# A change to a kernel

A Trainium2 kernel in raw Bass. Each change is traced through the code before it is run; then its result is given, and at the end why.

## The inputs

From the reference program:

~~~python
kernel_name = 'mk_adaln_d2_jaxref_r8_42ce68'
~~~

The reference program's inputs, by name, type and shape:

~~~text
L0_attn_x: float32 [2, 1024, 128]
L0_attn_W_rvk: float32 [384, 128]
L0_attn_W_out: float32 [128, 128]
L0_attn_time_decay: float32 [128]
L0_attn_time_first: float32 [128]
L0_ffn_Wr: float32 [128, 8]
L0_ffn_br: float32 [8]
L0_ffn_W1: float32 [8, 128, 512]
L0_ffn_b1: float32 [8, 512]
L0_ffn_W2: float32 [8, 512, 128]
L0_ffn_b2: float32 [8, 128]
L0_c: float32 [2, 128]
L0_wmod: float32 [128, 768]
L1_attn_time_maa_x: float32 [1, 1, 128]
L1_attn_time_maa_w: float32 [1, 1, 128]
L1_attn_time_maa_k: float32 [1, 1, 128]
L1_attn_time_maa_v: float32 [1, 1, 128]
L1_attn_time_maa_r: float32 [1, 1, 128]
L1_attn_time_maa_g: float32 [1, 1, 128]
L1_attn_maa_w1: float32 [128, 160]
L1_attn_maa_w2: float32 [5, 32, 128]
L1_attn_time_decay: float32 [1, 1, 128]
L1_attn_td_w1: float32 [128, 64]
L1_attn_td_w2: float32 [64, 128]
L1_attn_u: float32 [16, 8]
L1_attn_Wr: float32 [128, 128]
L1_attn_Wk: float32 [128, 128]
L1_attn_Wv: float32 [128, 128]
L1_attn_Wg: float32 [128, 128]
L1_attn_Wo: float32 [128, 128]
L1_attn_ln_g: float32 [128]
L1_attn_ln_b: float32 [128]
L1_ffn_W1: float32 [8, 512, 128]
L1_ffn_W2: float32 [8, 128, 512]
L1_ffn_Wr: float32 [8, 128]
L1_c: float32 [2, 128]
L1_wmod: float32 [128, 768]
~~~

## The kernel

This version passes the check below. Parts that the changes do not touch are left out, as marked.

~~~python
from contextlib import ExitStack
import numpy as np
import concourse.bass as bass
from concourse import mybir
F32 = mybir.dt.float32
F32R = mybir.dt.float32r
I32 = mybir.dt.int32
ALU = mybir.AluOpType
ACT = mybir.ActivationFunctionType
AX_X = mybir.AxisListType.X
P = 128
NB = 2
T = 1024
N = NB * T
BLK = 512
NBLK = N // BLK
BPB = T // BLK
NT = T // P
NE = 8
FH = 512
NC = FH // P
HALVES = 2 * NB
TOPK = 2
NQ = (TOPK * T + NE * (P - 1)) // P
# ... lines 25 to 27 left out
XG, WR, YR, HID = 8, 6, 8, 2
# ... lines 29 to 31 left out
HK = 8
EMIX = 32
EDEC = 64
LN_EPS = 1e-5
# ... lines 36 to 43 left out
NCOL = 16
MIXES = ("w", "k", "v", "r", "g")
SLOTS = BPB * HK
KVR_PAIR = ((0, 1, 3), (2, 0, 1))
TABLE = ("gelu_and_others", "silu_and_others")
EXP = ("natural_log_exp_and_others", "exp_and_others")
LOG = "natural_log_exp_and_others"
# ... lines 51 to 74 stand in the diff
    for _ in parts:
        pass
def merged(order, **streams):
    for parts in streams.values():
        next(parts, None)
    for item in order.split():
        for _ in range(int(item[1:] or 1)):
# ... lines 82 to 95 left out
def program(nc, x_d, wrvk_d, wout0_d, cols_d, wmod_d, wp_d, b1_d, b2_d, br_d, wr_d,
# ... lines 97 to 99 left out
    with ExitStack() as ctx:
        def sb(name, shape, dt=F32):
            return ctx.enter_context(nc.sbuf_tensor(name, shape, dt))
        def sem(name):
            return ctx.enter_context(nc.semaphore(name))
        x = sb("x", [P, N])
        H = sb("H", [P, NB, T + 1])
        w_ring = sb("w_ring", [P, WR, 2 * FH])
        xg = sb("xg", [P, XG, P])
        xs = sb("xs", [P, 2, GRP * P])
        hid = sb("hid", [P, HID, NC * P])
        ys = sb("ys", [P, YR, P])
        htok = sb("htok", [P, NT, P])
        v_hi = sb("v_hi", [P, T], F32R)
        v_lo = sb("v_lo", [P, T], F32R)
        sel = sb("sel", [P, HK, P], F32R)
# ... lines 116 to 122 stand in the diff
        cond = sb("cond", [P, 2 * NB])
        one_c = sb("one_c", [P, 2, 2, NB])
        gate = sb("gate", [P, 2, 2, NB])
        wdec = sb("wdec", [P, 1])
        b1 = sb("b1", [P, NE * NC])
        b2 = sb("b2", [P, P])
        br = sb("br", [P, NE])
        wr = sb("wr", [P, 2, NE])
        maaw1 = sb("maaw1", [P, 5 * EMIX])
        maaw2 = sb("maaw2", [P, P])
        maaw2g = sb("maaw2g", [EMIX, P])
        tdw1 = sb("tdw1", [P, EDEC])
        tdw2 = sb("tdw2", [EDEC, P])
        wproj = sb("wproj", [P, 5, P])
        consts = sb("consts", [P, 11, P])
        ident = consts[:, 9, :]
# ... lines 139 to 147 stand in the diff
        earlier = sb("earlier", [P, P])
        tile0 = sb("tile0", [P, NE * NT])
        fills = sb("fills", [P, NT])
        row1 = sb("row1", [P, TOPK * NT])
        small = sb("small", [P, 12, NT])
        sm3 = sb("sm3", [P, 5, NT, NE])
        taken = sb("taken", [P, 3, NE, NT])
# ... lines 155 to 175 left out
        at = [0]
        def blk(ap, i):
            return ap[:, i * BLK:(i + 1) * BLK]
        def view(width):
            a = arena[:, at[0]:at[0] + width]
            at[0] += width
            return a
        xc, sq = [None] * NB, [None] * NB
        xc[0], sq[0], xc[1], sq[1] = view(T), view(T), view(T), view(T)
        ln_end = at[0]
# ... lines 186 to 189 left out
        sel_raw = A0[1]["bb"][:, 0:HK * P].rearrange("p (j n) -> p j n", n=P)
        at[0] = ln_end
# ... lines 192 to 195 left out
        A1.append(A1[0] | {"G": xc[1]})
        y0, xx = [view(T), sq[1]], [view(T), late["xx"]]
        mixA, mixB, td1 = [view(T), late["mixA"]], [view(T), late["mixB"]], [view(T), late["td1"]]
        xf = [[view(T), view(T)], [late["xf0"], late["xf1"]]]
        yy = [xx[0], xf[0][1]]
        kv = [blk(mixA[0], i) for i in range(2)]
        prod = [blk(mixB[0], 0), blk(mixB[0], 1), blk(td1[0], 0)]
        S = [view(BLK + 1), view(BLK + 1)]
        PP = ctx.enter_context(nc.psum_tensor("PP", [P, 8, BLK], F32))
        def per_batch(name):
            return [sem(f"{name}{b}") for b in range(NB)]
        s_x = [sem(f"x_loaded{i}") for i in range(NBLK)]
# ... lines 208 to 213 stand in the diff
        s_mean, s_xc, s_sq = per_batch("ln_mean"), per_batch("ln_centred"), per_batch("ln_squared")
        s_var, s_dg, s_rs = per_batch("ln_var"), per_batch("ln_inverse_on_diagonal"), per_batch("ln_inverse_spread")
        s_h = per_batch("ln_h")
        s_xup = per_batch("x_updated")
        s_kvr = per_batch("attn0_products")
        s_ev0 = list(zip(per_batch("attn0_k_evacuated"), per_batch("attn0_v_evacuated"), per_batch("attn0_r_evacuated")))
        s_pp, s_arg = per_batch("attn0_running_max"), per_batch("attn0_exp_args")
# ... lines 221 to 224 left out
        s_logit, s_lev, s_lexp = sem("logits"), sem("logits_shifted"), sem("logits_exp")
        s_hps, s_htok, s_hrow = sem("h_turned"), sem("h_turned_copied"), sem("h_rows_stored")
        s_taken, s_rank, s_expert = sem("experts_taken"), sem("ranks_counted"), sem("block_experts")
        s_inrow, s_inv, s_idx = sem("slots_spread"), sem("slots_inverted"), sem("slot_indices")
        s_less, s_src = sem("second_less_first"), sem("slot_sources")
        s_b1q, s_b2q = sem("block_bias1"), sem("block_bias2")
        s_w = [sem(f"expert_loaded{p}") for p in range(WR)]
        s_xg = [sem(f"rows_gathered{p}") for p in range(XG)]
        s_xt, s_xs = sem("rows_turned"), sem("rows_turned_copied")
        s_p1, s_hid, s_p2, s_ys = sem("first_products"), sem("hidden"), sem("second_products"), sem("rows_weighted")
        s_sc = [sem(f"rows_scattered{p}") for p in range(YR)]
        s_yt = [sem(f"rows_of_tokens{k}") for k in range(BPB)]
        s_sum, s_fin = sem("token_sums"), sem("token_sums_turned")
        s_mx, s_mxa, s_mxd = sem("attn1_proj_products"), sem("attn1_act_read"), sem("attn1_dve_read")
        s_xmx, s_xf = sem("attn1_mixed_input"), sem("attn1_mix_ready")
        s_wexp, s_dec, s_G = sem("attn1_decay_rate"), sem("attn1_decay"), sem("attn1_output_gate")
        s_ruk, s_q, s_y0 = sem("attn1_ruk"), sem("attn1_q"), sem("attn1_y0")
# ... lines 242 to 248 stand in the diff
            return H[:, b, 1 + o:1 + o + BLK]
        def ln_bank(l, b, i):
            return PP[:, 4 + i if (l, b) == (0, 1) else 5 - i if (l, b) == (2, 1) else 6 + i, :]
        def side(i):
            return PP[:, 6 + i, :]
        def spread_bank(j):
            return PP[:, 5 if j % 2 else 6, :]
        def sums(h, k):
            return side(k) if h >= NB else turn if h else rest
# ... lines 258 to 268 left out
        NACT = sum(r == "act" for _, r in JOBS)
        NDVE = len(JOBS) - NACT
        def read_count(b, idx, i):
            who = JOBS[idx][1]
            before = sum(r == who for _, r in JOBS[:idx])
            jobs = NACT if who == "act" else NDVE
            return (s_mxa if who == "act" else s_mxd), BPB * (jobs * b + before) + i + 1
        def job(name):
            return [n for n, _ in JOBS].index(name)
# ... lines 278 to 282 left out
        def _(sp):
            sp.dma_start(cols[:], cols_d).then_inc(s_cols, 16)
            for i in range(BPB):
                sp.dma_start(blk(x, i), blk(x_d, i)).then_inc(s_x[i], 16)
            sp.dma_start(consts[:, HK:, :], const_d[:, 2 * HK:, :]).then_inc(s_const, 16)
            sp.dma_start(H[:, 0, 1:1 + 6 * P], wmod_d[:, 0, :]).then_inc(s_mod_in[0], 16)
            sp.dma_start(wrvk[:], wrvk_d).then_inc(s_a0w, 16)
            for i in range(BPB, NBLK):
                sp.dma_start(blk(x, i), blk(x_d, i)).then_inc(s_x[i], 16)
            sp.dma_start(H[:, 1, 1:1 + 6 * P], wmod_d[:, 1, :]).then_inc(s_mod_in[1], 16)
            sp.dma_start(wout0[:], wout0_d).then_inc(s_a0w, 16)
            sp.dma_start(sel_raw, const_d[:, 0:HK, :]).then_inc(s_sel, 16)
            sp.dma_start(consts[:, 0:HK, :], const_d[:, HK:2 * HK, :]).then_inc(s_sel, 16)
            sp.dma_start(b1[:], b1_d).then_inc(s_small, 16)
            sp.wait_ge(s_set, 3)
            sp.dma_start(b2[0:NE, :], b2_d).then_inc(s_small, 16)
            sp.dma_start(br[:], br_d.partition_broadcast(P)).then_inc(s_small, 16)
            sp.dma_start(wr[:], wr_d).then_inc(s_small, 16)
            sp.dma_start(maaw1[:], maaw1_d).then_inc(s_a1w, 16)
            sp.dma_start(maaw2[:], maaw2_d[0:P, :]).then_inc(s_a1w, 16)
            sp.dma_start(maaw2g[:], maaw2_d[P:P + EMIX, :]).then_inc(s_a1w, 16)
            sp.dma_start(tdw1[:], tdw1_d).then_inc(s_a1w, 16)
            sp.dma_start(tdw2[:], tdw2_d).then_inc(s_a1w, 16)
            sp.dma_start(wproj[:], wproj_d).then_inc(s_a1w, 16)
            def load_w(h, q):
                n = NQ * h + q
                if n >= WR:
                    sp.wait_ge(s_p2, n - WR + 1)
                e = sp.value_load(expert[0:1, h % 2, q:q + 1], min_val=0, max_val=2 * NE - 1)
                sp.dma_start(w_ring[:, n % WR, :], wp_d[bass.ds(e, 1)].rearrange("o p n -> p (o n)")).then_inc(s_w[n % WR], 16)
# ... lines 313 to 318 stand in the diff
                    sp.wait_ge(s_sc[p], 16 * ((NQ * (h + 1) - 1 - p) // YR + 1))
                if h:
                    sp.wait_ge(s_fin, BPB * h)
                rows = y_rows[h].rearrange("(r t p) n -> p r t n", r=TOPK, p=P)
                for k in range(BPB):
                    part = slice(4 * k, 4 * k + 4)
                    for r in range(TOPK):
                        sp.dma_start(yt[:, r, part, :], rows[:, r, part, :]).then_inc(s_yt[k], 16)
# ... lines 327 to 331 left out
                    first_w(h + 1)
                rows_of_tokens(h)
                if h in (1, 2):
                    first_w(h + 1)
            for i in range(NBLK):
                sp.wait_ge(s_xup[i // BPB], 3 * BPB + i % BPB + 1)
                sp.dma_start(blk(out_d, i), blk(x, i)).then_inc(s_done, 16)
# ... lines 339 to 355 stand in the diff
                n = NQ * h + q
                if q == 0:
                    pool.wait_ge(s_src, h + 1)
                    pool.wait_ge(s_hrow, 16 * (h + 1))
                if n >= XG:
                    pool.wait_ge(s_xt, n - XG + 1)
# ... lines 362 to 380 left out
            merged(ORDER["POOL"], g=gathers(), s=scatters())
        @block.scalar
        def _(act):
# ... lines 384 to 388 left out
            act.wait_ge(s_cols, 16)
            table(TABLE[1])
            act.activation(cond[:], cols[:, C_COND:C_COND + 2 * NB], ACT.Silu).then_inc(s_silu, 1)
            table(*EXP)
            act.activation(wdec[:], cols[:, C_TD0:C_TD0 + 1], ACT.Exp).then_inc(s_silu, 1)
            def layer_norm(l, b):
# ... lines 395 to 402 stand in the diff
                    act.wait_ge(s_kvr[b], n + 1)
                    act.activation(A["KVR"[n]], pair(KVR_PAIR[b][n]), func).then_inc(s_ev0[b][n], 1)
                yield
                leave(0)
                yield
                leave(1)
# ... lines 409 to 425 left out
            def route(h):
                for k in range(2):
# ... lines 428 to 432 left out
                    act.activation(htok[:, 4 * k:4 * k + 4, :].rearrange("p t n -> p (t n)"), rest, ACT.Copy).then_inc(s_htok, 1)
# ... lines 434 to 441 left out
            def turned(h, g):
                n = NG * h + g
                last = in_group(g)[-1]
                act.wait_ge(s_xt, NQ * h + last + 1)
# ... lines 446 to 449 left out
                act.activation(xs[:, n % 2, 0:width], turn[:, 0:width], ACT.Copy).then_inc(s_xs, 1)
# ... lines 451 to 468 left out
            def weighted(h, q):
# ... lines 470 to 475 left out
                act.activation(ys[:, n % YR, :], PP[:, 2 + n % 2, 0:P], ACT.Copy,
# ... lines 477 to 492 left out
            def decay(b):
                for i in range(BPB):
                    at = blk(A1[b]["dec"], i)
                    act.wait_ge(*read_count(b, job("td2"), i))
                    table(*EXP)
                    act.activation(at, at, ACT.Exp, bias=cols[:, C_TD1:C_TD1 + 1]).then_inc(s_wexp, 1)
                for i in range(BPB):
                    at = blk(A1[b]["dec"], i)
                    act.wait_ge(s_wexp, BPB * b + i + 1)
                    act.activation(at, at, ACT.Exp, scale=-1.0).then_inc(s_dec, 1)
            def attn1_proj(b):
                for idx, (name, reader) in enumerate(JOBS):
                    if reader != "act":
                        continue
                    for i in range(BPB):
# ... lines 508 to 518 left out
                        elif name == "td2":
                            act.activation(blk(A1[b]["dec"], i), src, ACT.Copy).then_inc(s_mxa, 1)
                        elif name == "g":
                            act.activation(blk(A1[b]["G"], i), src, ACT.Copy).then_inc(s_mxa, 1)
                        else:
                            act.activation(blk(A1[b][name.upper()], i), src, ACT.Copy).then_inc(s_mxa, 1)
                    if name == "td2":
                        yield
                        decay(b)
            def output_gate(b):
                yield
                for i in range(BPB):
                    act.wait_ge(*read_count(b, job("g"), i))
                    table(TABLE[1])
                    act.activation(blk(A1[b]["G"], i), blk(A1[b]["G"], i), ACT.Silu).then_inc(s_G, 1)
# ... lines 534 to 541 stand in the diff
                yield from layer_norm(1, b)
                yield from route(b)
                yield from layer_norm(2, b)
                yield from attn1_proj(b)
                yield from output_gate(b)
                yield from group_norm(b)
                yield from layer_norm(3, b)
# ... lines 549 to 551 left out
        def _(pe):
            def modulation():
                for l in range(2):
# ... lines 555 to 557 left out
                    for j in range(6):
                        last = pe.matmul(mod_ps(l)[:, j * NB:(j + 1) * NB], H[:, l, 1 + j * P:1 + (j + 1) * P],
                                         cond[:, l * NB:(l + 1) * NB], start=True, stop=True)
                    last.then_inc(s_modps, 1)
            def layer_norm(l, b):
                k0 = BPB * l
                yield
                if (l, b) == (2, 0):
                    pe.wait_ge(s_h[1], 2 * BPB)
                    pe.wait_ge(s_a1w, 16 * 6)
                if (l, b) == (2, 1):
                    pe.wait_ge(s_hid, NC * NB * NQ)
                    pe.wait_ge(s_ys, NB * NQ)
                    pe.wait_ge(s_xup[0], 3 * BPB)
# ... lines 572 to 592 stand in the diff
                    if n == 0:
                        pe.wait_ge(s_a0w, 16)
                        pe.wait_ge(s_modc, 1)
                        pe.wait_ge(s_h[b], BPB)
                    if n == 1 and b == 0:
                        pe.wait_ge(s_modc, 2)
                    if b and n:
                        pe.wait_ge(s_ev0[0][n - 1], 1)
                    for i in range(BPB):
                        last = pe.matmul(PP[:, 2 * KVR_PAIR[b][n] + i, :], wrvk[:, at0:at0 + P],
                                         h_blk(BPB * b + i), start=True, stop=True)
                    last.then_inc(s_kvr[b], 1)
            def attn0_out(b):
# ... lines 606 to 610 left out
                else:
                    pe.wait_ge(s_h[0], 2 * BPB)
                for i in range(BPB):
                    pe.matmul(side(i), wout0[:], blk(A0[b]["p"], i), start=True, stop=True).then_inc(s_out0[b], 1)
            def route(h):
                F, b = h // NB, h % NB
                yield
# ... lines 618 to 624 stand in the diff
                    pe.wait_ge(s_idx, 1)
                if h == NB:
                    pe.wait_ge(s_h[1], 3 * BPB)
                if h == NB + 1:
                    pe.wait_ge(s_idx, h)
                for n in range(NT):
                    last = pe.matmul(rest[:, n * NE:(n + 1) * NE], H[:, b, 1 + n * P:1 + (n + 1) * P], wr[:, F, :],
                                     start=True, stop=True)
                last.then_inc(s_logit, 1)
                for k in range(2):
# ... lines 635 to 639 left out
                    for n in range(4):
                        at = 1 + (4 * k + n) * P
                        last = pe.transpose(rest[:, n * P:(n + 1) * P], H[:, b, at:at + P], ident)
                    last.then_inc(s_hps, 1)
# ... lines 644 to 647 left out
                pe.matmul(rest[:, 0:NE * NT], ones[:], taken[:, 2].rearrange("p e t -> p (e t)"), start=False, stop=True)
                pe.matmul(rest[:, NE * NT:NE * NT + NE], ones[:], taken[:, 1, :, NT - 1], start=True, stop=True,
                          skip_group_check=True).then_inc(s_rank, 1)
                for k in range(2):
                    yield
                    pe.wait_ge(s_inrow, 2 * h + k + 1)
                    for n in range(NT):
                        i = NT * k + n
                        last = pe.matmul(rest[:, 0:2 * NQ], inrow[b][:, i, :], inblk[:, i].rearrange("p a q -> p (a q)"),
                                         start=(i == 0), stop=(i == TOPK * NT - 1))
                last.then_inc(s_inv, 1)
            def turned(h, g):
# ... lines 660 to 662 left out
                for q in in_group(g):
# ... lines 664 to 666 left out
                    pe.transpose(turn[:, o:o + P], xg[:, m % XG, :], ident).then_inc(s_xt, 1)
            def stage1(h, q):
# ... lines 669 to 675 left out
                for c in range(NC):
                    last = pe.matmul(PP[:, n % 2, c * P:(c + 1) * P], w_ring[:, n % WR, c * P:(c + 1) * P],
                                     xs[:, g % 2, o:o + P], start=True, stop=True)
                last.then_inc(s_p1, 1)
            def stage2(h, q):
# ... lines 681 to 684 left out
                if h < NB:
                    if q == 0:
                        pe.wait_ge(s_b2q, h + 1)
                    pe.matmul(ps, b2q[:, h % 2, q:q + 1].broadcast_to([P, P]), b2[:], start=True, stop=False)
                for c in range(NC):
                    pe.wait_ge(s_hid, NC * n + c + 1)
                    last = pe.matmul(ps, hid[:, n % HID, c * P:(c + 1) * P], w_ring[:, n % WR, FH + c * P:FH + (c + 1) * P],
                                     start=(c == 0 and h >= NB), stop=(c == NC - 1))
                last.then_inc(s_p2, 1)
# ... lines 694 to 716 left out
            def finish(h):
                b = h % NB
                for k in range(BPB):
# ... lines 720 to 731 left out
                    for n in range(BLK // P):
                        last = pe.transpose(sums(h, k)[:, n * P:(n + 1) * P], yt[:, 0, 4 * k + n, :], ident)
                    last.then_inc(s_fin, 1)
            def attn1_proj(b):
                for idx, (name, reader) in enumerate(JOBS):
                    for i in range(BPB):
# ... lines 738 to 744 left out
                        if name in ("mixA", "mixB"):
                            pe.wait_ge(s_xmx, BPB * b + i + 1)
                            lhs, rows = (maaw1[:, 0:P], P) if name == "mixA" else (maaw1[:, P:5 * EMIX], EMIX)
                            src = y0[b]
# ... lines 749 to 767 left out
            def attn1_state(b):
                def bonus(i):
                    pe.wait_ge(s_ruk, BPB * b + i + 1)
                    if i:
                        pe.wait_ge(s_kv, SLOTS * b + HK * i)
                    pe.matmul(side(0), headones, blk(yy[b], i), start=True, stop=True).then_inc(s_q, 1)
                def spread(i, j):
                    n = SLOTS * b + HK * i + j
# ... lines 776 to 782 left out
                def gather(i, j):
                    n = SLOTS * b + HK * i + j
                    pe.wait_ge(s_prod, n + 1)
                    if i and j == 0:
                        pe.wait_ge(s_y, BPB * b + i)
                    pe.matmul(side(1), consts[:, j, :], prod[n % 3], start=(j == 0), stop=(j == HK - 1),
                              skip_group_check=True).then_inc(s_yps, 1)
                def inputs(i):
                    yield (ST_BLOCK * i)
                    bonus(i)
                    for j in range(HK):
                        yield (ST_BLOCK * i + ST_SPREAD + j)
                        spread(i, j)
                def sums(i):
                    for j in range(HK):
# ... lines 798 to 801 left out
                pe.wait_ge(s_mxd, BPB * NDVE * (b + 1))
                if b:
                    pe.wait_ge(s_idx, 3)
                yield from woven(chained(inputs(i) for i in range(BPB)), chained(sums(i) for i in range(BPB)))
            def group_norm(b):
                heads = P // HK
                yield
# ... lines 809 to 821 stand in the diff
                    pe.wait_ge(s_ge, BPB * b + i + 1)
                    for n in range(BLK // P):
                        last = pe.matmul(side(i)[:, n * P:(n + 1) * P], blk(yy[b], i)[:, n * P:(n + 1) * P], ident,
                                         start=True, stop=True)
                    last.then_inc(s_gr, 1)
                yield
                for i in range(BPB):
                    pe.wait_ge(s_yn, BPB * b + i + 1)
                    pe.matmul(side(i), wproj[:, 4, :], blk(y0[b], i), start=True, stop=True).then_inc(s_out1, 1)
# ... lines 831 to 845 left out
            merged(ORDER["PE"], a=batch(0), b=batch(1), m=modulation(), t=all_turned(), f=all_first(), s=all_second(),
                   e=finish(NB))
        @block.vector
        def _(dve):
            chain = [0]
            def link(ins):
                chain[0] += 1
                ins.then_inc(s_chain, 1)
                dve.wait_ge(s_chain, chain[0])
            def col(c):
                return cols[:, c:c + 1]
            def modulation():
                for l in range(2):
# ... lines 859 to 866 left out
                        dve.tensor_scalar(wdec[:], wdec[:], -1.0, None, ALU.mult).then_inc(s_mod, 1)
                    yield
                    link(dve.tensor_scalar(gate_sgn[:, l], ga, 0.0, 2.0, ALU.is_ge, ALU.mult))
                    link(dve.tensor_scalar(gate_sgn[:, l], gate_sgn[:, l], -1.0, None, ALU.add))
                    link(dve.tensor_tensor(gate_abs[:, l], gate_sgn[:, l], ga, ALU.mult))
                    link(dve.scalar_tensor_tensor(gate[:, l], gate_abs[:, l], GATE_FLOOR, gate_sgn[:, l], ALU.max,
                                                  ALU.mult))
# ... lines 874 to 921 stand in the diff
                prev = A["pp"][:, 0:T]
                dve.wait_ge(s_ev0[b][0], 1)
                dve.tensor_tensor_scan(A["pp"][:, 1:T + 1], wdec[:, 0:1].broadcast_to([P, T]), A["K"], NEG_BIG,
                                       ALU.add, ALU.max).then_inc(s_pp[b], 1)
                yield
                dve.wait_ge(s_pp[b], 1)
                dve.scalar_tensor_tensor(A["dE1"], prev, wdec[:, 0:1], A["pp"][:, 1:T + 1], ALU.add,
                                         ALU.subtract).then_inc(s_arg[b], 1)
                yield
                dve.tensor_tensor(A["dE2"], A["K"], A["pp"][:, 1:T + 1], ALU.subtract).then_inc(s_arg[b], 1)
# ... lines 932 to 935 left out
                dve.scalar_tensor_tensor(A["d2"], A["K"], col(C_U0), A["p"], ALU.add, ALU.subtract).then_inc(s_arg[b], 1)
                yield
                dve.tensor_tensor(A["d1"], prev, A["p"], ALU.subtract).then_inc(s_arg[b], 1)
# ... lines 939 to 979 left out
            def attn0_add(b):
                yield
                for i in range(BPB):
                    k = BPB * b + i
                    dve.wait_ge(s_out0[b], i + 1)
                    dve.scalar_tensor_tensor(blk(x, k), side(i), gate[:, 0, 0, b:b + 1], blk(x, k),
                                             ALU.mult, ALU.add).then_inc(s_xup[b], 1)
            def over_experts(k):
                return small[:, k, :].unsqueeze(2).broadcast_to([P, NT, NE])
            def route(h):
# ... lines 990 to 993 left out
                if F == 0:
                    dve.wait_ge(s_small, 16 * 4)
                    dve.tensor_tensor(sm3[:, 0], logits, br[:].unsqueeze(1).broadcast_to([P, NT, NE]), ALU.add).then_inc(s_lev, 1)
# ... lines 997 to 999 left out
                dve.wait_ge(s_const, 16)
                def pick(k, onehot):
                    link(dve.tensor_reduce(small[:, k, :], sm3[:, 0], AX_X, ALU.max))
                    link(dve.tensor_tensor(sm3[:, 2], sm3[:, 0], over_experts(k), ALU.is_equal))
                    link(dve.tensor_tensor(sm3[:, 2], sm3[:, 2], ranks, ALU.mult))
                    link(dve.tensor_reduce(small[:, k + 1, :], sm3[:, 2], AX_X, ALU.max))
                    link(dve.tensor_tensor(sm3[:, onehot], sm3[:, 2], over_experts(k + 1), ALU.is_equal))
# ... lines 1007 to 1012 left out
                dve.tensor_tensor(flat[2], flat[1], flat[0], ALU.subtract).then_inc(s_taken, 1)
                dve.tensor_tensor(small[:, 7, :], small[:, 5, :], small[:, 3, :], ALU.subtract).then_inc(s_less, 1)
# ... lines 1015 to 1017 left out
                link(dve.tensor_tensor(full[:], count.unsqueeze(2).broadcast_to([P, NE, NT]),
                                       fills[:].unsqueeze(1).broadcast_to([P, NE, NT]), ALU.is_gt))
                link(dve.tensor_reduce(blocks[:, 0, :], full[:], AX_X, ALU.add))
                link(dve.tensor_tensor_scan(blocks[:, 1, :], ones[:, 0:NE], blocks[:, 0, :], 0.0, ALU.mult, ALU.add))
                link(dve.tensor_tensor(blocks[:, 2, :], blocks[:, 1, :], blocks[:, 0, :], ALU.subtract))
                link(dve.scalar_tensor_tensor(place[:], blocks[:, 2, :].unsqueeze(2).broadcast_to([P, NE, NT]), float(P),
                                              rest[:, 0:NE * NT].rearrange("p (e t) -> p e t", t=NT), ALU.mult, ALU.add))
                link(dve.tensor_tensor(mine[:], sm3[:, 3:5],
                                       place[:].rearrange("p e t -> p t e").unsqueeze(1).broadcast_to([P, TOPK, NT, NE]), ALU.mult))
                link(dve.tensor_reduce(spot[:, 0].rearrange("p (k t) -> p k t", k=TOPK), mine[:], AX_X, ALU.add))
                link(dve.tensor_scalar(spot[:, 2], spot[:, 0], 0.5 - P / 2, P * ROUND, ALU.add, ALU.add))
                link(dve.scalar_tensor_tensor(spot[:, 3], spot[:, 2], P * ROUND, spot[:, 0], ALU.subtract, ALU.subtract))
                yield
                half = TOPK * NT // 2
                dve.tensor_tensor(ohq[:], blockat[:].unsqueeze(1).broadcast_to([P, TOPK * NT, NQ]),
                                  spot[:, 2].unsqueeze(2).broadcast_to([P, TOPK * NT, NQ]), ALU.is_equal)
# ... lines 1034 to 1037 left out
                dve.tensor_tensor(inblk[:, :, 0, :], ohq[:], row1[:].unsqueeze(2).broadcast_to([P, TOPK * NT, NQ]), ALU.mult)
                gates = small[:, 9:9 + TOPK, :].rearrange("p k t -> p (k t)")
                dve.tensor_tensor(inblk[:, :, 1, :], ohq[:], gates.unsqueeze(2).broadcast_to([P, TOPK * NT, NQ]), ALU.mult)
                dve.tensor_tensor(inrow[b][:, 0:half], upneg[:].unsqueeze(1).broadcast_to([P, half, P]),
                                  spot[:, 3, 0:half].unsqueeze(2).broadcast_to([P, half, P]), ALU.is_equal).then_inc(s_inrow, 1)
                dve.tensor_tensor(inrow[b][:, half:], upneg[:].unsqueeze(1).broadcast_to([P, half, P]),
                                  spot[:, 3, half:].unsqueeze(2).broadcast_to([P, half, P]), ALU.is_equal).then_inc(s_inrow, 1)
                yield
                link(dve.tensor_tensor(over[:], blocks[:, 1, :].unsqueeze(1).broadcast_to([P, NQ, NE]),
                                       upto[:, 0:NQ].unsqueeze(2).broadcast_to([P, NQ, NE]), ALU.is_le))
# ... lines 1048 to 1051 left out
                if F == 0:
                    yield
                    dve.wait_ge(s_small, 16 * 4)
                    dve.tensor_scalar(b2q[:, p, :], who[:, 1, :], pidx[:, 0:1], None, ALU.is_equal).then_inc(s_b2q, 1)
                    dve.wait_ge(s_hrow, 16 * (h + 1))
                    link(dve.tensor_tensor(over[:], upto[:, 0:NE].unsqueeze(1).broadcast_to([P, NQ, NE]),
                                           who[:, 1, :].unsqueeze(2).broadcast_to([P, NQ, NE]), ALU.is_equal))
                    link(dve.tensor_tensor(b1x, over[:].unsqueeze(2).broadcast_to([P, NQ, NC, NE]),
                                           b1[:].rearrange("p (e c) -> p c e", c=NC).unsqueeze(1).broadcast_to([P, NQ, NC, NE]),
# ... lines 1061 to 1066 left out
                link(dve.tensor_scalar(skip[:], rest[:, 0:NQ], 0.0, NOWHERE, ALU.is_equal, ALU.mult))
                dve.tensor_copy(slot_gate[:, p, :], rest[:, NQ:2 * NQ])
                dve.scalar_tensor_tensor(dest[:, p, :], rest[:, 0:NQ], -1.0, skip[:], ALU.add, ALU.add).then_inc(s_idx, 1)
            def finish(h):
# ... lines 1071 to 1076 left out
                for k in range(BPB):
                    yield
                    dve.wait_ge(s_fin, BPB * h + k + 1)
                    at = blk(x, BPB * b + k)
                    dve.scalar_tensor_tensor(at, sums(h, k), gate[:, F, 1, b:b + 1], at, ALU.mult, ALU.add).then_inc(s_xup[b], 1)
            def attn1_proj(b):
                for i in range(BPB):
                    yield
                    h = h_blk(BPB * b + i)
                    hprev = H[:, b, i * BLK:(i + 1) * BLK]
                    dve.wait_ge(s_h[b], BPB * 3)
                    link(dve.tensor_tensor(blk(xx[b], i), hprev, h, ALU.subtract))
                    dve.scalar_tensor_tensor(blk(y0[b], i), blk(xx[b], i), col(C_MAA), h, ALU.mult, ALU.add).then_inc(s_xmx, 1)
                users = [job(n) for n in ("td1", "k", "v", "r", "g")]
                f = 0
                for idx, (name, reader) in enumerate(JOBS):
                    if reader != "dve":
                        continue
                    for i in range(BPB):
                        yield
                        at = blk(xf[b][f % 2], i)
# ... lines 1098 to 1100 left out
                        dve.scalar_tensor_tensor(at, job_bank(b, idx, i), col(C_MAA + 1 + f), blk(xx[b], i), ALU.add,
                                                 ALU.mult).then_inc(s_mxd, 1)
                        dve.wait_ge(*read_count(b, idx, i))
                        dve.tensor_tensor(at, at, h_blk(BPB * b + i), ALU.add).then_inc(s_xf, 1)
                    f += 1
            def attn1_state(b):
                A = A1[b]
                def outer(i, j):
                    n = SLOTS * b + HK * i + j
# ... lines 1110 to 1113 left out
                def state(i, j):
                    n = SLOTS * b + HK * i + j
# ... lines 1116 to 1124 left out
                    dve.tensor_tensor_scan(S[n % 2][:, 1:BLK + 1], blk(A["dec"], i), kv[n % 2], start, ALU.mult,
                                           ALU.add).then_inc(s_S, 1)
                    if i == 0:
                        dve.wait_ge(s_S, n + 1)
                        link(dve.tensor_copy(carry[:, j:j + 1], S[n % 2][:, BLK:BLK + 1]))
                    dve.wait_ge(s_S, n + 1)
                    dve.tensor_tensor(prod[n % 3], blk(A["R"], i), S[n % 2][:, 0:BLK], ALU.mult).then_inc(s_prod, 1)
                def bonus(i):
                    dve.wait_ge(s_q, BPB * b + i + 1)
                    dve.tensor_tensor(blk(y0[b], i), blk(A["V"], i), side(0), ALU.mult).then_inc(s_y0, 1)
                def take(i):
                    dve.wait_ge(s_yps, SLOTS * b + HK * (i + 1))
                    dve.wait_ge(s_y0, BPB * b + i + 1)
                    dve.tensor_tensor(blk(yy[b], i), blk(y0[b], i), side(1), ALU.add).then_inc(s_y, 1)
                def states(i):
                    yield (ST_BLOCK * i + 2)
                    bonus(i)
                    for j in range(HK + 1):
                        yield (ST_BLOCK * i + ST_OUTER + j)
                        if j < HK:
# ... lines 1145 to 1155 left out
                for i in range(BPB):
                    dve.scalar_tensor_tensor(blk(yy[b], i), blk(A["R"], i), col(C_U1), blk(A["K"], i), ALU.mult,
# ... lines 1158 to 1161 left out
                for k in range(2):
                    link(dve.memset(S[k][:, 0:1], 0.0))
                dve.tensor_copy(v_hi[:], A["V"]).then_inc(s_vsp, 1)
                dve.wait_ge(s_vsp, 2 * b + 1)
                dve.tensor_tensor(v_lo[:], A["V"], v_hi[:].bitcast(F32), ALU.subtract).then_inc(s_vsp, 1)
                yield from woven(chained(states(i) for i in range(BPB)), takes())
            def group_norm(b):
# ... lines 1169 to 1189 stand in the diff
                                             ALU.mult).then_inc(s_yn, 1)
                yield
                for i in range(BPB):
                    k = BPB * b + i
                    dve.wait_ge(s_out1, k + 1)
                    dve.scalar_tensor_tensor(blk(x, k), side(i), gate[:, 1, 0, b:b + 1], blk(x, k),
                                             ALU.mult, ALU.add).then_inc(s_xup[b], 1)
# ... lines 1197 to 1216 left out
            merged(ORDER["DVE"], a=batch(0), b=batch(1), m=modulation(), e=finish(NB))
def kernel(**inputs):
# ... lines 1219 to 1221 left out
    I = {k: np.asarray(v) for k, v in inputs.items()}
# ... lines 1223 to 1234 left out
    def expert_pack(w1, w2):
        w2 = w2.reshape(NE, NC, P, P).transpose(0, 2, 1, 3).reshape(NE, P, FH)
        return np.concatenate([w1, w2], axis=2)
    rows = np.arange(P)
    head, within = rows // HK, rows % HK
    same = (head[:, None] == head[None, :])
    consts = np.zeros((P, 19, P), f32)
    for j in range(HK):
        m = (same & (within == j)[:, None]).astype(f32)
        consts[:, j, :] = m
        consts[:, HK + j, :] = m.T
# ... lines 1246 to 1248 left out
    arrays = {
# ... lines 1250 to 1258 left out
        "b2": I["L0_ffn_b2"],
# ... lines 1260 to 1279 left out
~~~

## The check

Each version is built for the chip and then run in the instruction-level simulator with its race detector on. The run must end, and the outputs must be finite and agree with the reference within bounds. A version can fail by a data race, a semaphore race, a deadlock, NaN or inf, wrong values, a read of memory that it has not written, or a refusal by the build. The simulator fills memory that was never written with NaN and refuses most reads of bytes that still belong to an earlier tile.

## Change 1, to the kernel above

~~~diff
--- before.py
+++ after.py
@@ -51,24 +51,10 @@
 TANH = ("exp_and_others", "gelu_and_others", "silu_and_others", "sigmoid_and_others")
 SIGMOID = "sigmoid_and_others"
 ORDER = {
-    "POOL":
-        "g15 s g2 s2 g3 s g s g2 s6 g2 s2 g2 s2 g2 s2 g s2 g2 s2 g2 s2 g2 s2 g2 s g2 s2 g2 s g4 s17 g12 s g4 "
-        "s g4 s g s g2 s19 g7 s g2 s2 g s g s g2 s2 g s g s2 g s g s g3 s2 g s2 g2 s7",
-    "ACT":
-        "a b a9 b2 a3 b2 t b2 h t h b2 t w h t w2 h2 w b w h2 w2 t h2 w b w b2 h2 w2 t h2 w2 h2 w2 t h2 w2 h2 "
-        "w2 t h2 w2 h t h w2 t h2 w2 h t h w h w2 h a w h t h w2 h2 w a w a17 t h2 w2 h w h w h w t h2 w2 h w "
-        "h2 w2 h a w h2 w2 a b2 a3 b17 t2 h t w h w h w t h w h w h w h w t h w h w h w h w t h b w h2 w2 h t "
-        "h w2 b h w h2 w2 h2 w b w b h b h w2 t h w t h2 w2 h t w h w h2 w2 h t w h2 w2 h w h w t h2 w2 h2 w2 "
-        "t h2 w2 h2 w2 t h2 w2 h w",
-    "PE":
-        "a m a b m a4 b a b a2 b2 a b a6 t f t f3 t s2 t s f t b s b s b f2 s2 b f2 t b s b s b f b f s2 b2 "
-        "f2 t s2 f2 s2 f2 t s2 f2 s2 f2 t s2 f2 s t s f2 s2 f t f s f a s2 a f a s a t f2 s a s t f2 s a s "
-        "a26 f2 a t a4 s a2 s a2 f a2 s a2 f a s f a3 s a5 f2 a2 s a2 s a2 f a2 s a f2 a s a s a f a s a f2 "
-        "s2 a3 b a b a b3 a b a3 b4 a2 b22 t b t f t s b4 t f b2 s b2 f b2 s b2 f b s t f b3 s f b5 s f b2 s "
-        "b2 f b2 s b2 t f b s f b s f b s b f b s b t f2 s2 b f2 s b s b f b s f2 s b s f2 b s b s b f2 b s2 "
-        "b2 e2 t f s t f2 s2 f t s f s f2 s2 f t s f2 s2 f s f s t f2 s2 f2 s2 t f2 s2 f2 s2 t f2 s2 f s b2",
-    "DVE":
-        "a2 m2 a3 b m2 a15 b a b a b a3 b a b a5 b24 a49 b a b2 a3 b6 a b a3 b a b47 e4 b4",
+    "PE": "",
+    "ACT": "",
+    "POOL": "",
+    "DVE": "",
 }
 ST_BLOCK, ST_SPREAD, ST_OUTER, ST_GATHER, ST_TAKE = HK + 2, 2, 3, 5, HK + 6
 def run(parts):
@@ -116,7 +102,8 @@
         cols = sb("cols", [P, NCOL])
         wrvk = sb("wrvk", [P, 3 * P])
         wout0 = sb("wout0", [P, P])
-        jmean = sb("jmean", [P, P])
+        centre = sb("centre", [P, P])
+        mean_c = sb("mean_c", [P, 1])
         mod = sb("mod", [P, 2, 6, NB])
         gate_abs = sb("gate_abs", [P, 2, 2, NB])
         gate_sgn = sb("gate_sgn", [P, 2, 2, NB])
@@ -139,9 +126,10 @@
         headones = consts[:, 8, :]
         ranks = consts[:, 10, 0:NT * NE].rearrange("p (t e) -> p t e", e=NE)
         ones = sb("ones", [P, P])
-        ln_rs = sb("ln_rs", [P, 3, BPB, BLK // P])
+        ln_rs = sb("ln_rs", [P, NB, 3, BPB, BLK // P])
         gn_rs = sb("gn_rs", [P, 3, BPB, BLK // P, P // HK])
-        headmean = sb("headmean", [P, P])
+        headcentre = sb("headcentre", [P, P])
+        headmean = sb("headmean", [P, P // HK])
         carry = sb("carry", [P, HK])
         upto = sb("upto", [P, P])
         pidx = sb("pidx", [P, 1])
@@ -208,6 +196,7 @@
         s_cols, s_small, s_mod_in = sem("cols_loaded"), sem("small_loaded"), per_batch("mod_loaded")
         s_a0w, s_a1w = sem("attn0_weights_loaded"), sem("attn1_weights_loaded")
         s_const, s_sel, s_set = sem("consts_loaded"), sem("selectors_loaded"), sem("constants_set")
+        s_part, s_centre = sem("head_shares"), sem("centre_set")
         s_silu, s_modps, s_mod = sem("cond_silu"), sem("mod_products"), sem("mod_ready")
         s_modc = sem("mod_copied")
         s_chain = sem("dve_chain")
@@ -242,7 +231,7 @@
         s_vsp, s_vb, s_kv = sem("attn1_v_split"), sem("attn1_v_spread"), sem("attn1_kv")
         s_S, s_prod, s_yps, s_y = sem("attn1_state"), sem("attn1_r_state"), sem("attn1_y_added"), sem("attn1_y")
         s_gm, s_gc, s_gs, s_gv = sem("gn_mean"), sem("gn_centred"), sem("gn_squared"), sem("gn_var")
-        s_ge, s_gr = sem("gn_inverse_expanded"), sem("gn_inverse_spread")
+        s_grs, s_ge, s_gr = sem("gn_inverse"), sem("gn_inverse_expanded"), sem("gn_inverse_spread")
         s_yn, s_out1, s_done = sem("attn1_gated"), sem("attn1_out"), sem("out_stored")
         def h_blk(i):
             b, o = i // BPB, (i % BPB) * BLK
@@ -313,6 +302,8 @@
             def first_w(h):
                 sp.wait_ge(s_expert, h + 1)
                 for q in range(WR):
+                    if q == 2 and h != 1:
+                        sp.wait_ge(s_xt, NQ * h + 1)
                     load_w(h, q)
             def rows_of_tokens(h):
                 for p in range(YR):
@@ -339,17 +330,20 @@
             sp.wait_ge(s_done, 16 * NBLK)
         @block.gpsimd
         def _(pool):
-            pool.memset(jmean[:], 1.0 / P).then_inc(s_set, 1)
+            pool.iota(upto[:], [[1, P]], 0, 0, allow_small_or_imprecise_dtypes=True).then_inc(s_set, 1)
+            pool.iota(pidx[:], [[0, 1]], 0, 1, allow_small_or_imprecise_dtypes=True).then_inc(s_set, 1)
+            pool.memset(mean_c[:], 1.0 / P).then_inc(s_set, 1)
             pool.memset(ones[:], 1.0).then_inc(s_set, 1)
             pool.memset(b2[:], 0.0).then_inc(s_set, 1)
             pool.memset(H[:, :, 0:1], 0.0).then_inc(s_set, 1)
-            pool.iota(upto[:], [[1, P]], 0, 0, allow_small_or_imprecise_dtypes=True).then_inc(s_set, 1)
-            pool.iota(pidx[:], [[0, 1]], 0, 1, allow_small_or_imprecise_dtypes=True).then_inc(s_set, 1)
             pool.iota(tile0[:], [[0, NE], [1, NT]], 0, 0, allow_small_or_imprecise_dtypes=True).then_inc(s_set, 1)
             pool.iota(fills[:], [[P, NT]], 0, 0, allow_small_or_imprecise_dtypes=True).then_inc(s_set, 1)
             pool.iota(row1[:], [[P, TOPK * NT]], 1, 1, allow_small_or_imprecise_dtypes=True).then_inc(s_set, 1)
             pool.wait_ge(s_const, 16)
-            pool.tensor_scalar(headmean[:], headones, 1.0 / HK, None, ALU.mult).then_inc(s_set, 1)
+            pool.tensor_scalar(headmean[:], headones[:, 0:P:HK], 1.0 / HK, None, ALU.mult).then_inc(s_set, 1)
+            pool.tensor_scalar(headcentre[:], headones, -1.0 / HK, None, ALU.mult).then_inc(s_part, 1)
+            pool.wait_ge(s_part, 1)
+            pool.tensor_tensor(headcentre[:], headcentre[:], ident, ALU.add).then_inc(s_set, 1)
             pool.wait_ge(s_sel, 32)
             pool.tensor_copy(sel[:], sel_raw).then_inc(s_set, 1)
             def gather(h, q):
@@ -395,8 +389,9 @@
                 k0 = BPB * l
                 yield
                 for i in range(BPB):
-                    act.wait_ge(s_xc[b], k0 + i + 1)
-                    act.activation(blk(sq[b], i), blk(xc[b], i), ACT.Square).then_inc(s_sq[b], 1)
+                    act.wait_ge(s_mean[b], k0 + i + 1)
+                    act.activation(blk(sq[b], i), ln_bank(l, b, i), ACT.Square).then_inc(s_sq[b], 1)
+                    act.activation(blk(xc[b], i), ln_bank(l, b, i), ACT.Copy).then_inc(s_xc[b], 1)
             def attn0(b):
                 A = A0[b]
                 def leave(n, func=ACT.Copy):
@@ -534,8 +529,9 @@
             def group_norm(b):
                 yield
                 for i in range(BPB):
-                    act.wait_ge(s_gc, BPB * b + i + 1)
-                    act.activation(blk(yy[b], i), blk(y0[b], i), ACT.Square).then_inc(s_gs, 1)
+                    act.wait_ge(s_gm, BPB * b + i + 1)
+                    act.activation(blk(yy[b], i), side(i), ACT.Square).then_inc(s_gs, 1)
+                    act.activation(blk(y0[b], i), side(i), ACT.Copy).then_inc(s_gc, 1)
             def batch(b):
                 yield from layer_norm(0, b)
                 yield from attn0(b)
@@ -572,21 +568,29 @@
                 for i in range(BPB):
                     if l == 0:
                         pe.wait_ge(s_x[BPB * b + i], 16)
-                        pe.wait_ge(s_set, 2)
+                        pe.wait_ge(s_centre, 1)
                     else:
                         pe.wait_ge(s_xup[b], k0 - BPB + i + 1)
-                    pe.matmul(ln_bank(l, b, i), jmean[:], blk(x, BPB * b + i), start=True, stop=True).then_inc(s_mean[b], 1)
-                yield
-                for i in range(BPB):
+                    pe.matmul(ln_bank(l, b, i), centre[:], blk(x, BPB * b + i), start=True, stop=True).then_inc(s_mean[b], 1)
+                yield
+                for i in range(BPB):
+                    if l == 0:
+                        pe.wait_ge(s_set, 4)
                     pe.wait_ge(s_sq[b], k0 + i + 1)
+                    pe.wait_ge(s_xc[b], k0 + i + 1)
                     for n in range(BLK // P):
                         last = pe.matmul(ln_bank(l, b, i)[:, n:n + 1], blk(sq[b], i)[:, n * P:(n + 1) * P],
-                                         jmean[:, 0:1], start=True, stop=True)
+                                         mean_c[:], start=True, stop=True)
                     last.then_inc(s_var[b], 1)
                 yield
                 for i in range(BPB):
-                    pe.wait_ge(s_dg[b], k0 + i + 1)
-                    pe.matmul(ln_bank(l, b, i), ones[:], blk(sq[b], i), start=True, stop=True).then_inc(s_rs[b], 1)
+                    if l == 0:
+                        pe.wait_ge(s_const, 16)
+                    pe.wait_ge(s_dg[b], l + 1)
+                    for n in range(BLK // P):
+                        last = pe.matmul(ln_bank(l, b, i)[:, n * P:(n + 1) * P],
+                                         ln_rs[:, b, 1, i, n:n + 1].broadcast_to([P, P]), ident, start=True, stop=True)
+                    last.then_inc(s_rs[b], 1)
             def attn0(b):
                 for n, at0 in enumerate((2 * P, P, 0)):
                     yield
@@ -618,7 +622,7 @@
                 pe.wait_ge(s_h[b], BPB * (2 * F + 2))
                 pe.wait_ge(s_small, 16 * 4)
                 pe.wait_ge(s_const, 16)
-                pe.wait_ge(s_set, 11)
+                pe.wait_ge(s_set, 12)
                 if h == 0:
                     pe.wait_ge(s_ev0[1][0], 1)
                 if h == 1:
@@ -809,13 +813,14 @@
                 for i in range(BPB):
                     pe.wait_ge(s_kv, SLOTS * (b + 1))
                     pe.wait_ge(s_y, BPB * (b + 1))
-                    pe.matmul(side(i), headmean[:], blk(yy[b], i), start=True, stop=True).then_inc(s_gm, 1)
+                    pe.matmul(side(i), headcentre[:], blk(yy[b], i), start=True, stop=True).then_inc(s_gm, 1)
                 yield
                 for i in range(BPB):
                     pe.wait_ge(s_gs, BPB * b + i + 1)
+                    pe.wait_ge(s_gc, BPB * b + i + 1)
                     for n in range(BLK // P):
                         last = pe.matmul(side(i)[:, n * heads:(n + 1) * heads], blk(yy[b], i)[:, n * P:(n + 1) * P],
-                                         headmean[:, 0:P:HK], start=True, stop=True)
+                                         headmean[:], start=True, stop=True)
                     last.then_inc(s_gv, 1)
                 yield
                 for i in range(BPB):
@@ -874,48 +879,42 @@
             def routing_constants():
                 yield
                 dve.wait_ge(s_set, 9)
+                dve.tensor_scalar(centre[:], upto[:], pidx[:, 0:1], -1.0 / P, ALU.is_equal, ALU.add).then_inc(s_centre, 1)
                 dve.tensor_scalar(earlier[:], upto[:], pidx[:, 0:1], None, ALU.is_gt)
                 dve.tensor_scalar(upneg[:], upto[:], -1.0, None, ALU.mult)
                 dve.tensor_scalar(blockat[:], upto[:, 0:NQ], float(P), P * ROUND, ALU.mult, ALU.add)
                 link(dve.tensor_scalar(tile0[:], tile0[:], 0.0, None, ALU.is_gt))
-            def inverse_root(at):
+            def inverse_root(at, ready):
                 v, y, w = at
                 link(dve.tensor_scalar(y.bitcast(I32), v.bitcast(I32), -0.5, ROOT_START, ALU.mult, ALU.add))
-                for _ in range(3):
+                for n in range(3):
                     link(dve.scalar_tensor_tensor(w, y, -0.5, v, ALU.mult, ALU.mult))
                     link(dve.tensor_tensor(w, w, y, ALU.mult))
-                    link(dve.scalar_tensor_tensor(y, w, 1.5, y, ALU.add, ALU.mult))
+                    better = dve.scalar_tensor_tensor(y, w, 1.5, y, ALU.add, ALU.mult)
+                    if n < 2:
+                        link(better)
+                better.then_inc(ready, 1)
             def layer_norm(l, b):
                 half, L = l % 2, l // 2
                 k0 = BPB * l
                 yield
                 for i in range(BPB):
-                    dve.wait_ge(s_mean[b], k0 + i + 1)
-                    dve.tensor_tensor(blk(xc[b], i), blk(x, BPB * b + i), ln_bank(l, b, i), ALU.subtract).then_inc(s_xc[b], 1)
-                yield
-                for i in range(BPB):
                     dve.wait_ge(s_var[b], k0 + i + 1)
-                    link(dve.tensor_scalar(ln_rs[:, 0, i, :], ln_bank(l, b, i)[:, 0:BLK // P], LN_EPS, None, ALU.add))
-                inverse_root([ln_rs[:, n].rearrange("p k t -> p (k t)") for n in range(3)])
-                if l == 0:
-                    dve.wait_ge(s_const, 16)
-                for i in range(BPB):
-                    dve.tensor_tensor(blk(sq[b], i).rearrange("p (t n) -> p t n", n=P),
-                                      ident.unsqueeze(1).broadcast_to([P, BLK // P, P]),
-                                      ln_rs[:, 1, i, :].unsqueeze(2).broadcast_to([P, BLK // P, P]),
-                                      ALU.mult).then_inc(s_dg[b], 1)
+                    link(dve.tensor_scalar(ln_rs[:, b, 0, i, :], ln_bank(l, b, i)[:, 0:BLK // P], LN_EPS, None, ALU.add))
+                inverse_root([ln_rs[:, b, n].rearrange("p k t -> p (k t)") for n in range(3)], s_dg[b])
                 for i in range(BPB):
                     yield
                     k = BPB * b + i
                     dve.wait_ge(s_mod, 2 if k0 + b == 0 else 3)
                     dve.wait_ge(s_rs[b], k0 + i + 1)
+                    dve.wait_ge(s_xc[b], k0 + i + 1)
                     link(dve.scalar_tensor_tensor(blk(xc[b], i), blk(xc[b], i), one_c[:, L, half, b:b + 1],
                                                   ln_bank(l, b, i), ALU.mult, ALU.mult))
                     dve.tensor_scalar(h_blk(k), blk(xc[b], i), mod[:, L, 3 * half, b:b + 1], None, ALU.add).then_inc(s_h[b], 1)
             def attn0_exponents(b):
                 A = A0[b]
                 yield
-                dve.wait_ge(s_set, 11)
+                dve.wait_ge(s_set, 12)
                 dve.memset(A["pp"][:, 0:1], NEG_BIG)
                 dve.memset(A["aa"][:, 0:1], 0.0)
                 link(dve.memset(A["bb"][:, 0:1], 0.0))
@@ -1169,21 +1168,18 @@
                 k0 = BPB * b
                 yield
                 for i in range(BPB):
-                    dve.wait_ge(s_gm, k0 + i + 1)
-                    dve.wait_ge(s_y, BPB * (b + 1))
-                    dve.tensor_tensor(blk(y0[b], i), blk(yy[b], i), side(i), ALU.subtract).then_inc(s_gc, 1)
-                yield
-                for i in range(BPB):
                     dve.wait_ge(s_gv, k0 + i + 1)
                     link(dve.tensor_scalar(gn_rs[:, 0, i].rearrange("p t h -> p (t h)"), side(i)[:, 0:BLK // HK],
                                            GN_EPS, None, ALU.add))
-                inverse_root([gn_rs[:, n].rearrange("p k t h -> p (k t h)") for n in range(3)])
+                inverse_root([gn_rs[:, n].rearrange("p k t h -> p (k t h)") for n in range(3)], s_grs)
+                dve.wait_ge(s_grs, b + 1)
                 for i in range(BPB):
                     dve.tensor_copy(blk(yy[b], i).rearrange("p (t h k) -> p t h k", h=P // HK, k=HK),
                                     gn_rs[:, 1, i].unsqueeze(3).broadcast_to([P, BLK // P, P // HK, HK])).then_inc(s_ge, 1)
                 for i in range(BPB):
                     yield
                     dve.wait_ge(s_gr, k0 + i + 1)
+                    dve.wait_ge(s_gc, k0 + i + 1)
                     dve.wait_ge(s_G, k0 + i + 1)
                     link(dve.scalar_tensor_tensor(blk(y0[b], i), blk(y0[b], i), col(C_LNG), side(i), ALU.mult, ALU.mult))
                     dve.scalar_tensor_tensor(blk(y0[b], i), blk(y0[b], i), col(C_LNB), blk(A1[b]["G"], i), ALU.add,
~~~

### Trace

1. The diff, in order.
 - `ORDER`: all four strings become `""`.
 - Buffers: `jmean` gives way to `centre` [P,P] and `mean_c` [P,1]. `ln_rs` gains an NB dimension. `headcentre` [P,P] is added and `headmean` narrows to [P,16].
 - Semaphores: `s_part`, `s_centre` and `s_grs` are new.
 - SP `first_w`: a wait on `s_xt` at q == 2 when h != 1.
 - Pool: the constants are reordered, with headcentre built in two ops.
 - ACT: Square and Copy read PSUM in layer and group norm, incrementing `s_sq`/`s_xc` and `s_gs`/`s_gc`.
 - PE: centring matmuls, a variance by `mean_c[:]`, a spread by a broadcast stationary operand, and a wait of 12 for 11.
 - DVE: `centre` is built, `inverse_root` takes `ready`, and the subtractions go.

2. Pool increments of `s_set`, before: jmean 1, ones 2, b2 3, H column 4, upto 5, pidx 6, tile0 7, fills 8, row1 9, headmean 10, sel 11. After: upto 1, pidx 2, mean_c 3, ones 4, b2 5, H column 6, tile0 7, fills 8, row1 9, headmean 10, headcentre 11, sel 12. The total of 12 matches the new `wait_ge(s_set, 12)` in route and `attn0_exponents`.

3. Every printed user of a middle value. DVE `dve.wait_ge(s_set, 9)` covers upto, pidx, tile0, fills and row1, all at or below 9. PE `pe.wait_ge(s_set, 4)` before the variance covers mean_c at 3. SP `sp.wait_ge(s_set, 3)` stands in unchanged lines, directly before `sp.dma_start(b2[0:NE, :], b2_d)`.

4. Does the value 3 still cover `pool.memset(b2[:], 0.0)`? Before, that memset made the third increment. Now the third belongs to mean_c, and the b2 memset makes the fifth. SP passes after upto, pidx and mean_c, and may issue the DMA while ones or b2 is still being filled.

5. Does anything else order the two writes? SP has no other printed wait before that DMA. Pool's first later wait is `pool.wait_ge(s_const, 16)`, which comes after the memset and concerns the consts load, not b2. `s_small` is not waited on by Pool before the memset. The bytes are b2 partitions 0 to 7, all 128 columns, written by the memset and by the DMA. With no edge in either direction, this is a write-write race. If the memset lands last, it also wipes the loaded bias.

6. H column 0: memset on H[:, :, 0:1], while SP writes `H[:, 0, 1:1 + 6 * P]`. Columns 1 onward are disjoint from column 0, so the move of that memset from count 4 to 6 does not touch the modulation load.

7. `centre`: `(upto == pidx) + (-1/P)`, identity minus 1/128, is symmetric, so `centre.T @ x` is x minus its mean. PE waits `s_centre` 1 before the first use, and the DVE write precedes its increment. Layers above 0 follow on PE in the same batch. Closed.

8. `headcentre`: the first op increments `s_part`, Pool waits 1, and the second op adds ident. ident is consts plane 9, loaded by `consts[:, HK:, :]` under `s_const`. The result, ident minus headones/8, is right. The Trainium skill's GPSIMD page says consecutive Pool instructions are not a barrier between cores; the `s_part` wait covers this pair.

9. Narrow headmean: `headones[:, 0:P:HK]` has 16 columns, the same ones the old matmul took by `headmean[:, 0:P:HK]`. The output slice is heads = 16 wide. Shapes agree.

10. Layer-norm banks: ACT reads the bank for Square and for Copy, and PE overwrites its columns 0 to 3 only after `s_sq` and `s_xc` reach k0+i+1. For b=0, l=0, i=0 both are 1. DVE reads the variance after `s_var`. The spread matmuls wait `s_dg[b]` for l+1, incremented once per layer by the last root step, which also follows the DVE variance reads through `link`. The final multiply waits `s_rs` and `s_xc`. The bank handoffs are ordered.

11. `ln_rs[:, b, 1, i, n:n+1].broadcast_to([P,P])` as stationary operand and ident as moving gives out[m, t] = rs[t] on all rows. That is the wanted spread. `s_const` is waited on at l == 0. Both operands are fp32 in SBUF.

12. Group norm: ACT writes yy and y0 after `s_gm`, and PE waits both `s_gs` and `s_gc` before reusing the bank. `s_gm` follows `s_y` at BPB*(b+1) and is the centring matmul's own increment, so overwriting yy comes after the centring matmul has read it. DVE waits `s_grs` b+1 before copying the root, and `s_gc` before using y0. Ordered.

13. Empty `ORDER`: `merged` advances each stream to its first yield, then does nothing in its loop. What handles the remainder is in lines 82 to 95, left out. If streams were drained one after another, layer norm l=2 of PE batch 0 would need `s_xup[0]` at 3. That needs finish(0), hence expert products from the later stream `s`, so it would hang. If nothing drained, SP would wait for `s_expert` for ever. The deciding lines are left out, so this stays a strong possibility of a hang.

14. New SP wait: with h = 0, q = 2, it asks `s_xt` 1, which needs gathered rows and one transpose, not weights. Under a suitable order this is no cycle by itself.

15. Ranking. The b2 write pair is unordered on every schedule and sits in the prologue, outside `merged`, so it is met early in simulation. The possible hang comes later, after work begins, and rests on unseen lines. The forecast is a data race on b2 between the Pool memset and the SP load, with a deadlock from the empty orders as the rival.

Verdict before the run: it fails with a data race (chance of passing: 3 in 100).

### Result

The version failed with a data race.

~~~text
RaceCondition: Single-core race (core 0)
WRITE(b2) without proper synchronization with prior op WRITE(b2) which is Pool instruction #10, but this WRITE is only synchronized with Pool instructions through #8. The current op is SDMA packets on HWDGE queue of SP (qSPDynamicHW) engines 0,1,2,3,4,5,6,7 (#13 on engine 0).
Prior Instruction I-1522 :  PL Memset out=[dt.float32@b2_set:[[128, 128], [1, 128]]] mode=Const constant=0  update:S[constants_set]++1
Current Instruction I-66 :  SP DMACopy wait:S[constants_set]>=3 out=[dt.float32@b2_set:[[128, 8], [1, 128]]] in=[dt.float32@b2_dram_set:[[128, 8], [1, 128]]] queue=qSPDynamicHW mode=Copy oob_is_err=True cce_op=AluOpType.bypass single_packet=False ant_dge_precooked=True  update:S[small_loaded]+=16
~~~

## Trying a fix

Step 4 found the race: current SP I-66 waits for `constants_set` 3, while prior Pool I-1522, the b2 memset, makes increment 5; the wait must be 5. Two rivals are left: `centre` must precede DVE's norm work, a place that step 7 did not weigh, and by step 13 empty `ORDER` likely drains dependent streams one by one. The old orders need DVE's two removed yields back.

~~~diff
--- before.py
+++ after.py
@@ -52,8 +52,22 @@
 SIGMOID = "sigmoid_and_others"
 ORDER = {
-    "PE": "",
-    "ACT": "",
-    "POOL": "",
-    "DVE": "",
+    "POOL":
+        "g15 s g2 s2 g3 s g s g2 s6 g2 s2 g2 s2 g2 s2 g s2 g2 s2 g2 s2 g2 s2 g2 s g2 s2 g2 s g4 s17 g12 s g4 "
+        "s g4 s g s g2 s19 g7 s g2 s2 g s g s g2 s2 g s g s2 g s g s g3 s2 g s2 g2 s7",
+    "ACT":
+        "a b a9 b2 a3 b2 t b2 h t h b2 t w h t w2 h2 w b w h2 w2 t h2 w b w b2 h2 w2 t h2 w2 h2 w2 t h2 w2 h2 "
+        "w2 t h2 w2 h t h w2 t h2 w2 h t h w h w2 h a w h t h w2 h2 w a w a17 t h2 w2 h w h w h w t h2 w2 h w "
+        "h2 w2 h a w h2 w2 a b2 a3 b17 t2 h t w h w h w t h w h w h w h w t h w h w h w h w t h b w h2 w2 h t "
+        "h w2 b h w h2 w2 h2 w b w b h b h w2 t h w t h2 w2 h t w h w h2 w2 h t w h2 w2 h w h w t h2 w2 h2 w2 "
+        "t h2 w2 h2 w2 t h2 w2 h w",
+    "PE":
+        "a m a b m a4 b a b a2 b2 a b a6 t f t f3 t s2 t s f t b s b s b f2 s2 b f2 t b s b s b f b f s2 b2 "
+        "f2 t s2 f2 s2 f2 t s2 f2 s2 f2 t s2 f2 s t s f2 s2 f t f s f a s2 a f a s a t f2 s a s t f2 s a s "
+        "a26 f2 a t a4 s a2 s a2 f a2 s a2 f a s f a3 s a5 f2 a2 s a2 s a2 f a2 s a f2 a s a s a f a s a f2 "
+        "s2 a3 b a b a b3 a b a3 b4 a2 b22 t b t f t s b4 t f b2 s b2 f b2 s b2 f b s t f b3 s f b5 s f b2 s "
+        "b2 f b2 s b2 t f b s f b s f b s b f b s b t f2 s2 b f2 s b s b f b s f2 s b s f2 b s b s b f2 b s2 "
+        "b2 e2 t f s t f2 s2 f t s f s f2 s2 f t s f2 s2 f s f s t f2 s2 f2 s2 t f2 s2 f2 s2 t f2 s2 f s b2",
+    "DVE":
+        "a2 m2 a3 b m2 a15 b a b a b a3 b a b a5 b24 a49 b a b2 a3 b6 a b a3 b a b47 e4 b4",
 }
 ST_BLOCK, ST_SPREAD, ST_OUTER, ST_GATHER, ST_TAKE = HK + 2, 2, 3, 5, HK + 6
@@ -284,5 +298,5 @@
             sp.dma_start(consts[:, 0:HK, :], const_d[:, HK:2 * HK, :]).then_inc(s_sel, 16)
             sp.dma_start(b1[:], b1_d).then_inc(s_small, 16)
-            sp.wait_ge(s_set, 3)
+            sp.wait_ge(s_set, 5)
             sp.dma_start(b2[0:NE, :], b2_d).then_inc(s_small, 16)
             sp.dma_start(br[:], br_d.partition_broadcast(P)).then_inc(s_small, 16)
@@ -880,5 +894,4 @@
                 yield
                 dve.wait_ge(s_set, 9)
-                dve.tensor_scalar(centre[:], upto[:], pidx[:, 0:1], -1.0 / P, ALU.is_equal, ALU.add).then_inc(s_centre, 1)
                 dve.tensor_scalar(earlier[:], upto[:], pidx[:, 0:1], None, ALU.is_gt)
                 dve.tensor_scalar(upneg[:], upto[:], -1.0, None, ALU.mult)
@@ -898,4 +911,5 @@
                 half, L = l % 2, l // 2
                 k0 = BPB * l
+                yield
                 yield
                 for i in range(BPB):
@@ -1168,4 +1182,5 @@
                 k0 = BPB * b
                 yield
+                yield
                 for i in range(BPB):
                     dve.wait_ge(s_gv, k0 + i + 1)
@@ -1211,4 +1226,6 @@
                 if b:
                     yield from finish(NB + b)
+            dve.wait_ge(s_set, 2)
+            dve.tensor_scalar(centre[:], upto[:], pidx[:, 0:1], -1.0 / P, ALU.is_equal, ALU.add).then_inc(s_centre, 1)
             merged(ORDER["DVE"], a=batch(0), b=batch(1), m=modulation(), e=finish(NB))
 def kernel(**inputs):
~~~

Count 5 puts the load behind the b2 memset. The earlier `centre` write needs only upto and pidx, so count 2 suffices. The old orders fit because the two empty DVE segments keep every printed yield count, and the new norm waits follow the old chain with the subtraction removed. The main risk is the new `s_xt` wait in `first_w`, or a left-out wait that relied on the old centring; a hidden hang or race is therefore possible. Chance of passing: 77 in 100.

The patched version passed the check.

The run confirms that no race on `b2` or other fault remains in the simulator; the patched version was not run on a chip. Count 5 cures the race. It is the least count that covers the memset in this Pool order; a higher count that is reached would order the load too, so the wait need not be exactly 5. The patch gives up the emptied `ORDER`. Restoring it rests on a guess at the left-out tail of `merged`, and moving `centre` on left-out lines of `batch`. No run tested the orders, the move or the two added yields alone, so their need is not proven.

## Why change 1 failed

The deciding rule is in the code and the message: a wait orders only the increments its value includes, whatever buffer those increments were once meant for. Before the change the third increment was the `b2` memset's own, so the unchanged SP wait protected the load. The Trainium skill's architecture page says that engines run in parallel and that unsynchronized access to the same memory is a real hazard. A chip is therefore exposed too: if the memset landed last, it would zero loaded bias rows (not run).

The trace in hindsight. The forecast was right, and steps 2 to 5 decided it. Step 13 rests on the left-out tail of `merged`; neither run settles whether the empty orders would hang, since the first stopped at the race and the patched version has the old orders back. Its count holds: for l=2 and i=0 the wait on `s_xup[0]` is 4 - 2 + 0 + 1 = 3, while `attn0_add(0)` gives 2. The patched version keeps the `s_xt` wait of step 14 and the paths of steps 8 to 12, and its run ended without a fault on them under the old orders. It issues `centre` before `merged`, so its run does not settle whether the place in `routing_constants` would have served; step 7 did not weigh that place, and the call of `routing_constants` stands in left-out lines.

To carry over. When a change reorders, inserts or removes instructions that increment one counting semaphore, recount which instruction each wait value now covers, including waits on other engines that the diff leaves untouched.
